# A change to a kernel

A Trainium2 kernel in Tile for eight cores. Each change is traced through the code before it is run; then its result is given, and at the end why.

## The inputs

From the reference program:

~~~python
kernel_name = 'mk_sandwich_d1_jaxref_r8_258cbe'
~~~

The reference program's inputs, by name, type and shape, before any split over the cores:

~~~text
L0_attn_x: bfloat16 [4, 1024, 256]
L0_attn_q_w: bfloat16 [256, 256]
L0_attn_k_w: bfloat16 [256, 256]
L0_attn_v_w: bfloat16 [256, 256]
L0_attn_q_b: bfloat16 [256]
L0_attn_k_b: bfloat16 [256]
L0_attn_v_b: bfloat16 [256]
L0_attn_out_w: bfloat16 [256, 256]
L0_attn_out_b: bfloat16 [256]
L0_ffn_ln1_w: bfloat16 [256]
L0_ffn_ln2_w: bfloat16 [256]
L0_ffn_Wq: bfloat16 [256, 256]
L0_ffn_Wk: bfloat16 [256, 256]
L0_ffn_Wv: bfloat16 [256, 256]
L0_ffn_Wo: bfloat16 [256, 256]
L0_ffn_A: bfloat16 [256, 16]
L0_ffn_B: bfloat16 [16, 1024]
L0_ffn_W_in_base: bfloat16 [1024, 256]
L0_ffn_W_up_base: bfloat16 [1024, 256]
L0_ffn_W_down: bfloat16 [256, 1024]
~~~

## The kernel

This version passes the check below. Parts that the changes do not touch are left out, as marked.

~~~python
import numpy as np
import concourse.tile as tile
import concourse.bass as bass
from concourse import mybir
from concourse.libnrt import PhysicalAddress, get_dma_mask_from_physical, logical_to_physical_core_id
F = mybir.ActivationFunctionType
A = mybir.AluOpType
X = mybir.AxisListType
f32, f16, bf16, i32 = mybir.dt.float32, mybir.dt.float16, mybir.dt.bfloat16, mybir.dt.int32
NEG = -1.0e30
MS = 64.0
GROUPS = [list(range(8))]
def input_shard_spec():
    return {"L0_attn_x": (("core_a", "core_b"), None, None)}
def _consts():
    perm = np.zeros((2, 128, 128), np.float16)
    mask = np.zeros((2, 64, 128), np.float32)
    for h in range(2):
        for i in range(64):
            perm[h, 64 * h + i, i] = 1
            perm[h, 64 * (1 - h) + i, 64 + i] = 1
        mask[h, :, :64] = np.where(np.arange(64)[None, :] <= np.arange(64)[:, None], 0.0, NEG)
        mask[h, :, 64:] = 0.0 if h == 1 else NEG
    mask = np.stack([np.tile(m.reshape(2, 32, 128).transpose(1, 0, 2), (4, 1, 1)) for m in mask])
    sel = np.zeros((128, 2, 64), np.float32)
    for p in range(128):
        for b in range(2):
            sel[p, b, 32 * b + p % 32] = 1
    r1 = np.zeros((128, 8, 32), np.float16)
    r2 = np.zeros((128, 8, 32), np.float16)
    fold = np.zeros((128, 128), np.float16)
    for h in range(8):
        for d in range(16):
            r1[h * 16 + d, h, d] = 1
            r2[h * 16 + d, h, d] = 1
            if d < 8:
                r1[h * 16 + d + 8, h, 16 + d] = -1
            else:
                r1[h * 16 + d - 8, h, 16 + d] = 1
    kc = np.zeros((128, 1), np.float32)
    for h in range(4):
        for d in range(16):
            fold[32 * h + d, 32 * h + d] = 1
            fold[32 * h + 16 + d, 32 * h + d] = 1
        kc[32 * h + 16: 32 * h + 18] = -MS
    shn = np.zeros((128, 128), np.float16)
    for h in range(4):
        shn[32 * h:32 * h + 32, 32 * h + 16] = 1.0 / 384
    inv = 1.0 / 10000.0 ** (np.arange(0, 16, 2, dtype=np.float32) / np.float32(16))
    fr = np.arange(1024, dtype=np.float32)[:, None] * inv.astype(np.float32)[None]
    emb = np.concatenate([fr, fr], -1).astype(np.float32)
    cs = np.concatenate([np.cos(emb), np.sin(emb)], -1).T.astype(np.float32)
    rope = np.tile(cs, (4, 1)).reshape(128, 8, 2, 64)
    return perm, mask, sel, r1.reshape(128, 256), r2.reshape(128, 256), fold, shn, kc, np.ascontiguousarray(rope)
def kernel(tc, ins, outs):
    nc = tc.nc
    out = outs[0]
    I = {k: v for k, v in ins.items()}
    PE, ACT, DVE, POOL = nc.tensor, nc.scalar, nc.vector, nc.gpsimd
    perm_n, mask_n, sel_n, r1_n, r2_n, fold_n, shn_n, kc_n, rope_n = _consts()
    perm_d = nc.inline_tensor(perm_n, name="c_perm")
    mask_d = nc.inline_tensor(mask_n, name="c_mask")
    sel_d = nc.inline_tensor(sel_n, name="c_sel")
    r1_d = nc.inline_tensor(r1_n, name="c_r1")
    r2_d = nc.inline_tensor(r2_n, name="c_r2")
    fold_d = nc.inline_tensor(fold_n, name="c_fold")
    shn_d = nc.inline_tensor(shn_n, name="c_shn")
    off_n = np.zeros((128, 1), np.float32)
    off_n[16::32] = -1.5 / 16
    off_d = nc.inline_tensor(off_n, name="c_off")
    kc_d = nc.inline_tensor(kc_n, name="c_kc")
    rope_d = nc.inline_tensor(rope_n, name="c_rope")
    id32_d = nc.inline_tensor(np.eye(128, dtype=np.float32), name="c_id32")
    from contextlib import ExitStack
    with ExitStack() as st:
        cp = st.enter_context(tc.sbuf_pool(name="cp", bufs=1))
        wp = st.enter_context(tc.sbuf_pool(name="wp", bufs=2))
        pp = st.enter_context(tc.sbuf_pool(name="pp", bufs=4))
        sp = st.enter_context(tc.sbuf_pool(name="sp", bufs=4))
        big = st.enter_context(tc.psum_pool(name="big", bufs=2))
        acc = st.enter_context(tc.psum_pool(name="acc", bufs=1))
        fil = st.enter_context(tc.psum_pool(name="fil", bufs=3))
        def C(shape, dt, name, tag=None):
            return cp.tile(shape, dt, name=name, tag=tag or name)
        def BIG(dt=f32, n=1024):
            return big.tile([128, n], dt, name="bg", tag="bg")
        acc_t = acc.tile([128, 2, 256], f32, name="acc_t")
        turn = {"acc": 0}
        def ACC():
            turn["acc"] ^= 1
            return acc_t[:, turn["acc"], :]
        def MIS(dt=f32):
            return fil.tile([128, 512 if dt == f32 else 1024], dt, name="fl", tag="fl")
        def evac(o, i, eng=None):
            if eng == "act":
                nc.scalar.copy(out=o, in_=i)
            else:
                nc.vector.tensor_copy(out=o, in_=i)
        pid = nc.sync.partition_id()
        pid_p = nc.gpsimd.partition_id()
        h = pid % 2
        x_d = I["L0_attn_x"]
        xall = C([128, 8, 256], bf16, "xall")
        xr = x_d[0].rearrange("(s p) d -> p s d", p=128)
        for q in range(4):
            nc.sync.dma_start(out=xall[:, 2 * q:2 * q + 2, :], in_=xr[:, 2 * q:2 * q + 2, :])
        wn = {}
        for nm in ["q", "k", "v", "out"]:
            t = C([128, 2, 256], bf16, "wn_" + nm)
            nc.scalar.dma_start(out=t[:], in_=I[f"L0_attn_{nm}_w"].rearrange("(c p) i -> p c i", p=128))
            wn[nm] = t
        r1 = C([128, 256], f16, "r1"); nc.sync.dma_start(out=r1[:], in_=r1_d[:, :])
        perm = C([128, 128], f16, "perm")
        nc.sync.dma_start(out=perm[:], in_=perm_d[bass.ds(h, 1), :, :].rearrange("a p c -> p (a c)"))
        ident = C([128, 128], f16, "ident"); nc.sync.dma_start(out=ident[:], in_=perm_d[0])
        identb = C([128, 128], bf16, "identb"); nc.vector.tensor_copy(out=identb[:], in_=ident[:])
        rope = C([128, 8, 2, 64], f32, "rope")
        nc.sync.dma_start(out=rope[:, :, 0, :], in_=rope_d[:, :, bass.ds(h, 1), :].rearrange("p s a i -> p s (a i)"))
        nc.sync.dma_start(out=rope[:, :, 1, :], in_=rope_d[:, :, bass.ds(1 - h, 1), :].rearrange("p s a i -> p s (a i)"))
        fold = C([128, 128], f16, "fold"); nc.sync.dma_start(out=fold[:], in_=fold_d[:, :])
        shn = C([128, 128], f16, "shn"); nc.sync.dma_start(out=shn[:], in_=shn_d[:, :])
        mhalf = C([128, 4], f32, "mhalf"); nc.gpsimd.memset(mhalf[:], -0.5)
        off = C([128, 1], f32, "off"); nc.sync.dma_start(out=off[:], in_=off_d[:, :])
        kc = C([128, 1], f32, "kc"); nc.sync.dma_start(out=kc[:], in_=kc_d[:, :])
        bqk = C([128, 2, 2], bf16, "bqk")
        nc.gpsimd.dma_start(out=bqk[:, 0, :], in_=I["L0_attn_q_b"].rearrange("(c p) -> p c", p=128))
        nc.gpsimd.dma_start(out=bqk[:, 1, :], in_=I["L0_attn_k_b"].rearrange("(c p) -> p c", p=128))
        brow = C([1, 2, 256], bf16, "brow")
        nc.gpsimd.dma_start(out=brow[0:1, 0, :], in_=I["L0_attn_v_b"].rearrange("(o d) -> o d", o=1))
        nc.gpsimd.dma_start(out=brow[0:1, 1, :], in_=I["L0_attn_out_b"].rearrange("(o d) -> o d", o=1))
        ones = C([1, 128], bf16, "ones"); nc.gpsimd.memset(ones[:], 1.0)
        id32 = C([128, 128], f32, "id32"); nc.sync.dma_start(out=id32[:], in_=id32_d[:, :])
        xown = C([128, 4, 256], bf16, "xown")
        xh = x_d[0].rearrange("(t s o i) d -> i s t o d", s=2, o=2, i=64)
        for s2 in range(2):
            nc.sync.dma_start(out=xown[64 * s2:64 * s2 + 64, :, :],
                              in_=xh[:, s2, :, bass.ds(h, 1), :].rearrange("i t a d -> i t (a d)"))
        r2 = C([128, 256], f16, "r2"); nc.sync.dma_start(out=r2[:], in_=r2_d[:, :])
        mask = C([128, 2, 128], bf16, "mask")
        nc.gpsimd.dma_start(out=mask[:], in_=mask_d[bass.ds(pid_p % 2, 1), :, :, :].rearrange("a p b c -> p (a b) c"))
        sel = C([128, 2, 64], bf16, "sel"); nc.gpsimd.dma_start(out=sel[:], in_=sel_d[:, :, :])
        for nm in ["Wq", "Wk", "Wv", "Wo"]:
            t = C([128, 2, 256], bf16, "wn_" + nm)
            nc.sync.dma_start(out=t[:], in_=I["L0_ffn_" + nm].rearrange("(c p) i -> p c i", p=128))
            wn[nm] = t
        am = C([128, 2, 16], bf16, "am")
        nc.sync.dma_start(out=am[:], in_=I["L0_ffn_A"].rearrange("(c p) r -> p c r", p=128))
        bm = C([128, 1024], bf16, "bm"); nc.gpsimd.memset(bm[:], 0.0)
        nc.sync.dma_start(out=bm[0:16, :], in_=I["L0_ffn_B"][:, :])
        lnw = C([128, 2, 2], bf16, "lnw")
        nc.gpsimd.dma_start(out=lnw[:, 0, :], in_=I["L0_ffn_ln1_w"].rearrange("(c p) -> p c", p=128))
        nc.gpsimd.dma_start(out=lnw[:, 1, :], in_=I["L0_ffn_ln2_w"].rearrange("(c p) -> p c", p=128))
        lnwf = C([128, 2, 2], f32, "lnwf"); nc.gpsimd.tensor_copy(out=lnwf[:], in_=lnw[:])
        win = C([128, 2, 8, 256], bf16, "win")
        for k, nm in enumerate(["W_in_base", "W_up_base"]):
            nc.sync.dma_start(out=win[:, k], in_=I["L0_ffn_" + nm].rearrange("(c p) i -> p c i", p=128))
        wdn = C([128, 2, 1024], bf16, "wdn")
        nc.sync.dma_start(out=wdn[:], in_=I["L0_ffn_W_down"].rearrange("(c p) i -> p c i", p=128))
        CH = ((0, 4), (4, 2), (6, 2))
        aown_x = [C([128, 128 * n + 16 * (c == 2)], f16, f"aown{c}") for c, (_, n) in enumerate(CH)]
        aoth_x = [C([128, 128 * n + 16 * (c == 2)], f16, f"aoth{c}") for c, (_, n) in enumerate(CH)]
        aoth_r = [C([128, 128 * n + 16 * (c == 2)], f16, f"aothr{c}") for c, (_, n) in enumerate(CH)]
        def chunk_view(ts):
            return [t[:, 0:128 * n].rearrange("p (c s i) -> p c s i", c=2, i=64) for t, (_, n) in zip(ts, CH)]
        aown, aoth, aoth2 = chunk_view(aown_x), chunk_view(aoth_x), chunk_view(aoth_r)
        flags = C([128, 4, 16], f32, "flags")
        good = C([1, 4], i32, "good")
        nc.gpsimd.memset(aown_x[2][:, 256:272], 0.0)
        gat = [C([128, 8, 256], bf16, f"gat{t}") for t in range(4)]
        yout = [C([128, 256], bf16, f"yout{t}") for t in range(4)]
        def rsqrt(y, v):
            n = v.shape[-1]
            b = sp.tile([128, 4], f32, name="rs_b", tag="rs_b")[:, 0:n]
            nc.vector.tensor_scalar(y.bitcast(i32), v.bitcast(i32), -0.5, 1597463007.0, A.mult, A.add)
            for it in range(2):
                nc.vector.tensor_tensor(b, y, y, A.mult)
                nc.vector.scalar_tensor_tensor(b, b, -0.5, v, A.mult, A.mult)
                nc.vector.scalar_tensor_tensor(y, b, 1.5, y, A.add, A.mult)
        def stats(mv, src):
            s6 = sp.tile([128, 6], f32, name="s6", tag="s6")
            nc.vector.bn_stats(s6[:], src)
            nc.vector.bn_aggr(mv, s6[:])
        def wtrans(src, rmat, name, eng, ln=None):
            w = C([128, 2, 512], bf16 if ln is None else f16, name)
            for ic in range(2):
                ps = MIS()
                for oc in range(2):
                    nc.tensor.matmul(ps[:, oc * 256:oc * 256 + 256], src[:, oc, ic * 128:ic * 128 + 128], rmat[:],
                                     start=True, stop=True)
                if ln is None:
                    evac(w[:, ic, :], ps[:, 0:512], eng)
                else:
                    nc.vector.tensor_scalar(w[:, ic, :], ps[:, 0:512], lnwf[:, ln, ic:ic + 1], None, A.mult)
            return w
        def wplain(src, name, eng, ln=None):
            w = C([128, 2, 256], bf16 if ln is None else f16, name)
            ps = MIS(bf16)
            for ic in range(2):
                for oc in range(2):
                    nc.tensor.transpose(ps[:, (ic * 2 + oc) * 128:(ic * 2 + oc + 1) * 128],
                                        src[:, oc, ic * 128:ic * 128 + 128], identb[:])
            if ln is None:
                evac(w[:].rearrange("p a b -> p (a b)"), ps[:, 0:512], eng)
            else:
                for ic in range(2):
                    nc.vector.tensor_scalar(w[:, ic, :], ps[:, ic * 256:ic * 256 + 256], lnwf[:, ln, ic:ic + 1], None,
                                            A.mult)
            return w
        wkT = wtrans(wn["k"], r1, "wkT", "act")
        wqT = wtrans(wn["q"], r1, "wqT", "act")
        bcol = C([128, 2, 4], f32, "bcol")
        ps = MIS()
        for j in range(2):
            for g in range(4):
                nc.tensor.matmul(ps[:, j * 4 + g:j * 4 + g + 1], r1[:, (g % 2) * 128:(g % 2) * 128 + 128],
                                 bqk[:, j, g // 2:g // 2 + 1], start=True, stop=True)
        evac(bcol[:].rearrange("p a b -> p (a b)"), ps[:, 0:8], "act")
        xnT = C([128, 2, 1024], f16, "xnT")
        mv = C([128, 8, 2], f32, "mv")
        rst = C([128, 8], f32, "rst")
        for half in range(2):
            for s in range(4 * half, 4 * half + 4):
                stats(mv[:, s, :], xall[:, s, :])
            hs_ = slice(4 * half, 4 * half + 4)
            va = sp.tile([128, 4], f32, name="va", tag="va")
            nc.vector.tensor_scalar(va[:], mv[:, hs_, 1], 1e-5, None, A.add)
            rsqrt(rst[:, hs_], va[:])
            for s in range(4 * half, 4 * half + 4):
                xn = wp.tile([128, 256], f16, name="xn", tag="xn", bufs=4)
                nc.vector.tensor_scalar(xn[:], xall[:, s, :], mv[:, s, 0:1], rst[:, s:s + 1], A.subtract, A.mult)
                if s % 2 == 0:
                    ps = MIS()
                for c in range(2):
                    nc.tensor.matmul(ps[:, c * 256 + (s % 2) * 128:c * 256 + (s % 2) * 128 + 128],
                                     xn[:, c * 128:c * 128 + 128], perm[:], start=True, stop=True)
                if s % 2 == 1:
                    evac(xnT[:, :, (s - 1) * 128:(s + 1) * 128],
# ... lines 238 to 242 left out
        V1 = V1f[:, :, 0:272].rearrange("p k (h d) -> p k h d", d=17)
        nc.gpsimd.memset(V1f[:, :, 272:288], 0.0)
        nc.gpsimd.memset(V1[:, :, :, 16:17], 1.0)
        xq = xnT[:].rearrange("p c (s o i) -> p c s o i", o=2, i=64)
        def rope_a(ps, bias, tab):
            t = wp.tile([128, 512], f16, name="rt", tag="rt", bufs=3)
            nc.vector.scalar_tensor_tensor(t[:], ps, bias, tab, A.add, A.mult)
            return t
        def rope_b(dst, t, shift, eng):
            if not shift:
                sq = wp.tile([128, 512], bf16, name="sq", tag="sq")
                nc.vector.tensor_tensor(sq[:], t[:], t[:], A.mult)
            p2 = MIS()[:]
            nc.tensor.matmul(p2, fold[:], t[:], start=True, stop=shift)
            if shift:
                if eng == "act":
                    nc.scalar.activation(dst, p2, F.Identity, bias=kc[:, 0:1])
                else:
                    nc.vector.tensor_scalar(dst, p2, kc[:, 0:1], None, A.add)
            else:
                nc.tensor.matmul(p2, shn[:], sq[:], start=False, stop=True)
                if eng == "act":
                    nc.scalar.activation(dst, p2, F.Identity, bias=off[:, 0:1])
                else:
                    nc.vector.tensor_scalar(dst, p2, off[:, 0:1], None, A.add)
        def projk(g, half, eng=None):
            T_ = {}
            def a():
                ps = MIS()
                for c in range(2):
                    nc.tensor.matmul(ps[:, 0:512], wkT[:, c, g * 128:g * 128 + 128],
                                     xnT[:, c, half * 512:half * 512 + 512], start=c == 0, stop=c == 1)
                T_["t"] = rope_a(ps[:, 0:512], bcol[:, 1, g:g + 1],
                                 rope[:].rearrange("p s o i -> p (s o i)")[:, half * 512:half * 512 + 512])
            def b():
                rope_b(K1[:, g, half * 512:half * 512 + 512], T_["t"], True, eng)
            return a, b
        def projq(g, eng=None):
            T_ = {}
            def a():
                ps = MIS()
                for c in range(2):
                    nc.tensor.matmul(ps[:, 0:512], wqT[:, c, g * 128:g * 128 + 128], xq[:, c, :, 0, :],
                                     start=c == 0, stop=c == 1)
                T_["t"] = rope_a(ps[:, 0:512], bcol[:, 0, g:g + 1], ropeq[:])
            def b():
                rope_b(Q1[:, g, :], T_["t"], False, eng)
            return a, b
        ropeq = C([128, 512], f32, "ropeq")
        nc.gpsimd.tensor_copy(out=ropeq[:].rearrange("p (s i) -> p s i", s=8), in_=rope[:, :, 0, :])
        def vproj1(kp, eng=None):
            ps = MIS()
            for k2 in range(2):
                kt = kp * 2 + k2
                for c in range(2):
                    nc.tensor.matmul(ps[:, k2 * 256:k2 * 256 + 256], xnT[:, c, kt * 128:kt * 128 + 128],
                                     wvT[:, c, :], start=c == 0, stop=False)
                nc.tensor.matmul(ps[:, k2 * 256:k2 * 256 + 256], ones[0:1, :], brow[0:1, 0, :],
                                 start=False, stop=True)
            evac(V1[:, kp * 2:kp * 2 + 2, :, 0:16],
                 ps[:, 0:512].rearrange("p (k h d) -> p k h d", k=2, d=16), eng)
        oT1, oT2 = {}, {}
        def warm(bg):
            nc.tensor.matmul(bg[:, 0:512], ident[:], xnT[:, 0, 0:512], start=True, stop=True)
        def attn1_units(cq, g, old=None):
            s0, ns = CH[cq]
            nq = ns * 64
            kpu = 512 // nq
            st_ = {}
            def unit(j):
                pts = []
                def S(p):
                    if j == 0 and p == 0:
                        st_["ac"] = ACC()
                        if g == 0 and old is None:
                            oT1[cq] = C([128, 4, nq], f32, f"oT1_{cq}")
                    bg = BIG()
                    if p == 0:
                        warm(bg)
                    for k in range(kpu):
                        kt = kpu * j + k
                        for r in (2 * p, 2 * p + 1):
                            nc.tensor.matmul(bg[:, (r % 2) * 512 + k * nq:(r % 2) * 512 + k * nq + nq],
                                             K1[32 * r:32 * r + 32, g, kt * 128:kt * 128 + 128],
                                             Q1[32 * r:32 * r + 32, g, s0 * 64:s0 * 64 + nq], start=True, stop=True)
                    pt = pp.tile([128, 1024], f16, name="p1", tag="p1")
                    nc.scalar.activation(pt[:], bg[:], F.Exp, scale=0.25)
                    pts.append(pt)
                def PV():
                    ac = st_["ac"]
                    for k in range(kpu):
                        kt = kpu * j + k
                        for r in range(4):
                            nc.tensor.matmul(ac[32 * r:32 * r + 32, 0:nq],
                                             V1f[:, kt, 17 * (4 * g + r):17 * (4 * g + r) + 32],
                                             pts[r // 2][:, (r % 2) * 512 + k * nq:(r % 2) * 512 + k * nq + nq],
                                             start=kt == 0, stop=kt == 7)
                    if kt == 7:
                        evac(oT1[cq][:, g, :], ac[:, 0:nq])
                return lambda: S(0), lambda: S(1), PV
            return [unit(j) for j in range(8 // kpu)]
        def normed_a(oT, t2, flag=None):
            ps = MIS()
# ... lines 346 to 348 left out
            if flag is not None:
                c1 = sp.tile([128, 16], f32, name="c1", tag="c1")
                nc.vector.tensor_scalar(c1[:], p4[:, :, 16], 0.01, None, A.is_ge)
                nc.vector.scalar_tensor_tensor(flag, p4[:, :, 16], 60000.0, c1[:], A.is_le, A.mult)
            rc = sp.tile([128, 16], f32, name="rc", tag="rc")
            nc.vector.reciprocal(rc[:], p4[:, :, 16])
            on = wp.tile([128, 256], f16, name="on", tag="on")
            nc.vector.tensor_tensor(on[:].rearrange("p (h d) -> p h d", d=16), p4[:, :, 0:16],
                                    rc[:].unsqueeze(2).to_broadcast([128, 16, 16]), A.mult)
            return on
        def normed_b(on, name):
            p2 = MIS(f16)
            for c in range(2):
                nc.tensor.transpose(p2[:, c * 128:c * 128 + 128], on[:, c * 128:c * 128 + 128], ident[:])
            ot = wp.tile([128, 2, 128], f16, name=name, tag=name)
            evac(ot[:].rearrange("p c q -> p (c q)"), p2[:, 0:256])
            return ot
        x1 = C([128, 4, 256], f32, "x1")
        hsn = C([128, 4, 256], f32, "hsn")
        def post1(cq, check=True):
            t0, nt = CH[cq][0] // 2, CH[cq][1] // 2
            P = {}
            def a():
                P["on"] = [normed_a(oT1[cq], t2, flags[:, t0 + t2, :] if check else None) for t2 in range(nt)]
            def a2():
                P["ot"] = [normed_b(P["on"][t2], f"ot1{t2}") for t2 in range(nt)]
            def b():
                P["ps"] = MIS()
                P["mv"] = sp.tile([128, 2, 2], f32, name="m1", tag="m1")
                for t2 in range(nt):
                    ps = P["ps"][:, t2 * 256:t2 * 256 + 256]
                    for c in range(2):
                        nc.tensor.matmul(ps, P["ot"][t2][:, c, :], woT[:, c, :], start=c == 0, stop=False)
                    nc.tensor.matmul(ps, ones[0:1, :], brow[0:1, 1, :], start=False, stop=True)
                for t2 in range(nt):
                    stats(P["mv"][:, t2, :], P["ps"][:, t2 * 256:t2 * 256 + 256])
                v = sp.tile([128, 2], f32, name="v1", tag="v1")
                r = sp.tile([128, 2], f32, name="r1", tag="r1")
                nc.vector.tensor_scalar(v[:, 0:nt], P["mv"][:, 0:nt, 1], 1e-5, None, A.add)
                rsqrt(r[:, 0:nt], v[:, 0:nt])
                m2 = sp.tile([128, 2, 2], f32, name="m2", tag="m2")
                for t2 in range(nt):
                    y = wp.tile([128, 256], f32, name="y1", tag="y1")
                    nc.vector.tensor_scalar(y[:], P["ps"][:, t2 * 256:t2 * 256 + 256], P["mv"][:, t2, 0:1],
                                            r[:, t2:t2 + 1], A.subtract, A.mult)
                    nc.vector.tensor_tensor(x1[:, t0 + t2, :], y[:], xown[:, t0 + t2, :], A.add)
                    stats(m2[:, t2, :], x1[:, t0 + t2, :])
                w = sp.tile([128, 2, 2], f32, name="w2", tag="w2")
                q = sp.tile([128, 2, 2], f32, name="q2", tag="q2")
                nc.vector.tensor_scalar(w[:, 0, 0:nt], m2[:, 0:nt, 1], 1e-5, None, A.add)
                nc.vector.tensor_scalar(w[:, 1, 0:nt], m2[:, 0:nt, 1], 1.0 + 1e-6, 1e-11, A.mult, A.add)
                if nt == 1:
                    nc.vector.tensor_copy(out=w[:, :, 1], in_=w[:, :, 0])
                rsqrt(q[:].rearrange("p a t -> p (a t)"), w[:].rearrange("p a t -> p (a t)"))
                P["rr"] = []
                for t2 in range(nt):
                    rr = wp.tile([128, 256], f16, name="rr", tag="rr")
                    nc.vector.tensor_scalar(rr[:], x1[:, t0 + t2, :], m2[:, t2, 0:1], q[:, 1, t2:t2 + 1], A.subtract,
                                            A.mult)
                    P["rr"].append(rr)
                for t2 in range(nt):
                    nc.gpsimd.tensor_scalar(hsn[:, t0 + t2, :], x1[:, t0 + t2, :], m2[:, t2, 0:1], q[:, 0, t2:t2 + 1],
                                            A.subtract, A.mult)
            def c():
                p2 = MIS(f16)
                for t2 in range(nt):
                    for cc_ in range(2):
                        o = cc_ * nt * 128 + t2 * 128
                        nc.tensor.transpose(p2[:, o:o + 128], P["rr"][t2][:, cc_ * 128:cc_ * 128 + 128], ident[:])
                evac(aown_x[cq][:, 0:256 * nt], p2[:, 0:256 * nt])
            def d():
                cf = sp.tile([128, 1], f32, name="cf", tag="cf")
                nc.vector.tensor_reduce(cf[:], flags[:].rearrange("p t h -> p (t h)"), X.X, A.add)
                nc.vector.tensor_copy(out=aown_x[2][:, 256:257], in_=cf[:])
            return [a, a2, b, c] + ([d] if check and cq == 2 else [])
        def decide():
            ps = MIS()
            for k, t in enumerate((aown_x[2], aoth_x[2])):
                nc.tensor.matmul(ps[0:1, 0:1], t[:, 256:257], onec[:, 0:1], start=k == 0, stop=k == 1)
            nc.vector.tensor_copy(out=good[0:1, 0:1], in_=ps[0:1, 0:1])
        def redo(cq):
            s0, ns = CH[cq]
            for r in range(4):
                nc.sync.dma_start(out=Q1[32 * r + 16:32 * r + 17, :, s0 * 64:(s0 + ns) * 64],
                                  in_=zero[0:1, :, 0:ns * 64])
            for a in range(2):
                for s4 in range(ns):
                    for r in range(4):
                        for b in range(2):
                            max_piece(cq, a, s4, r, b, Q1, K1)
                max_apply_a(cq, a, Q1)
                max_apply_b(cq, a, Q1)
            for g in range(4):
                for u in attn1_units(cq, g, oT1[cq]):
                    for f in u:
                        f()
            for f in post1(cq, False):
                f()
            swap(cq, 1)
        zero = C([1, 4, 256], f16, "zero"); nc.gpsimd.memset(zero[:], 0.0)
        onec = C([128, 1], f16, "onec"); nc.gpsimd.memset(onec[:], 1.0)
        K2 = C([128, 4, 8, 2, 64], f16, "K2")
        Q2 = C([128, 4, 512], f16, "Q2")
        Q2m = C([128, 4, 512], f16, "Q2m")
        Z = [C([128, 2, n, 128], f16, f"Z{c}") for c, (_, n) in enumerate(CH)]
        M = [C([128, 2, n, 4, 2], f32, f"M{c}") for c, (_, n) in enumerate(CH)]
        def proj2q(cq):
            s0, ns = CH[cq]
            nq = ns * 64
            gn = 512 // nq
            for gp in range(4 // gn):
                ps = MIS()
                for g2 in range(gn):
                    g = gn * gp + g2
                    for c in range(2):
                        nc.tensor.matmul(ps[:, g2 * nq:g2 * nq + nq], wq2T[:, c, g * 128:g * 128 + 128],
                                         aown[cq][:, c].rearrange("p s i -> p (s i)"), start=c == 0, stop=c == 1)
                evac(Q2[:, gn * gp:gn * gp + gn, s0 * 64:s0 * 64 + nq], ps[:].rearrange("p (g q) -> p g q", g=gn),
                     "act" if cq else None)
        def proj2k(cq, o, again=0):
            s0, ns = CH[cq]
            nq = ns * 64
            gn = 512 // nq
            src = (aown, (aoth, aoth2)[again])[o][cq]
            for gp in range(4 // gn):
                ps = MIS()
                for g2 in range(gn):
                    g = gn * gp + g2
                    for c in range(2):
                        nc.tensor.matmul(ps[:, g2 * nq:g2 * nq + nq], wk2T[:, c, g * 128:g * 128 + 128],
                                         src[:, c].rearrange("p s i -> p (s i)"), start=c == 0, stop=c == 1)
                k2o, k2i = K2[:, gn * gp:gn * gp + gn, s0:s0 + ns, o, :], ps[:].rearrange("p (g s i) -> p g s i", g=gn, i=64)
                if cq:
                    nc.scalar.activation(k2o, k2i, F.Identity, bias=kc[:, 0:1])
                else:
                    nc.vector.tensor_scalar(k2o, k2i, kc[:, 0:1], None, A.add)
        def proj2v(cq, again=0):
            s0, ns = CH[cq]
            for kp in range(0, ns, 2):
                ps = MIS()
                for k2 in range(2):
                    for o in range(2):
                        src = (aown, (aoth, aoth2)[again])[o][cq]
                        for c in range(2):
                            nc.tensor.matmul(ps[64 * o:64 * o + 64, k2 * 256:k2 * 256 + 256], src[:, c, kp + k2, :],
                                             wv2T[:, c, :], start=c == 0, stop=c == 1)
                evac(V2[:, s0 + kp:s0 + kp + 2, :, 0:16], ps[:].rearrange("p (k h d) -> p k h d", k=2, d=16),
                     "act" if cq else None)
        def max_piece(cq, a, s4, r, b, Q=None, K=None):
            s = CH[cq][0] + s4
            n = 512 if Q is not None else min((s + 1) * 128 - b * 512, 512)
            ps = MIS()
            diag = Q is None and s // 4 == b
            for half in range(2):
                g = 2 * a + half
                nc.tensor.matmul(ps[64 * half:64 * half + 64, 0:n],
                                 (Q2 if Q is None else Q)[32 * r:32 * r + 32, g, s * 64:s * 64 + 64],
                                 (K2[32 * r:32 * r + 32, g].rearrange("p s o i -> p (s o i)") if K is None else
                                  K[32 * r:32 * r + 32, g])[:, b * 512:b * 512 + n],
                                 start=True, stop=not diag)
                for q in range(2 if diag else 0):
                    nc.tensor.matmul(ps[64 * half:64 * half + 64, n - 128:n], sel[32 * r:32 * r + 32, q, :],
                                     mask[32 * r:32 * r + 32, q, :], start=False, stop=q == 1)
            nc.vector.tensor_reduce(M[cq][:, a, s4, r, b:b + 1], ps[:, 0:n], X.X, A.max)
        def max_apply_a(cq, a, Q=None):
            s0, ns = CH[cq]
            if s0 >= 4 or Q is not None:
                nc.vector.tensor_tensor(M[cq][:, a, :, :, 0], M[cq][:, a, :, :, 0], M[cq][:, a, :, :, 1], A.max)
            zz = Z[cq][:, a].rearrange("p s (r w) -> p s r w", w=32)
            nc.vector.tensor_scalar(zz[:, :, :, 16], M[cq][:, a, :, :, 0], 1.0 / MS, None, A.mult)
            nc.vector.scalar_tensor_tensor(zz[:, :, :, 17], M[cq][:, a, :, :, 0], 1.0 / MS, zz[:, :, :, 16], A.mult,
                                           A.subtract)
        def max_apply_b(cq, a, Q=None):
            s0, ns = CH[cq]
            nq = ns * 64
            for half in range(2):
                g = 2 * a + half
                ps = MIS()
                for s4 in range(ns):
                    nc.tensor.matmul(ps[:, s4 * 64:s4 * 64 + 64], Z[cq][64 * half:64 * half + 64, a, s4, :],
                                     ident[64 * half:64 * half + 64, 64 * half:64 * half + 64], start=True, stop=True)
                nc.vector.tensor_tensor((Q2m if Q is None else Q)[:, g, s0 * 64:s0 * 64 + nq], ps[:, 0:nq],
                                        (Q2 if Q is None else Q)[:, g, s0 * 64:s0 * 64 + nq], A.add)
        def maxes(cq):
            s0, ns = CH[cq]
            l0, l1 = [[lambda a=a, s4=s4, r=r, b=b: max_piece(cq, a, s4, r, b)
                       for s4 in range(ns) for b in range((s0 + s4) // 4 + 1) for r in range(4)] for a in range(2)]
            aa = [lambda a=a: max_apply_a(cq, a) for a in range(2)]
            ab = [lambda a=a: max_apply_b(cq, a) for a in range(2)]
            return l0 + aa[0:1] + l1[0:3] + ab[0:1] + l1[3:] + aa[1:], ab[1:]
        UN = {0: [[0, 1, 3], [2]], 1: [[0, 1, 2, 3], [4, 5]], 2: [[0, 1, 2, 3], [4, 5, 6, 7]]}
        def attn2_units(cq, g):
            s0_, ns = CH[cq]
            last = s0_ + ns
            st_ = {}
            def unit(ui):
                kts = UN[cq][ui]
                offs, tot, pts = [], 0, []
                for kt in kts:
                    s0 = max(kt, s0_)
                    offs.append((kt, tot, s0, (last - s0) * 64))
                    tot += (last - s0) * 64
                def S(p):
                    if ui == 0 and p == 0:
                        st_["ac"] = ACC()
                        if g == 0 and cq not in oT2:
                            oT2[cq] = C([128, 4, ns * 64], f32, f"oT2_{cq}")
                    bg = BIG()
                    for kt, o, s0, n in offs:
                        for r in (2 * p, 2 * p + 1):
                            nc.tensor.matmul(bg[:, (r % 2) * 512 + o:(r % 2) * 512 + o + n],
                                             K2[32 * r:32 * r + 32, g, kt].rearrange("p o i -> p (o i)"),
                                             Q2m[32 * r:32 * r + 32, g, s0 * 64:s0 * 64 + n],
                                             start=True, stop=kt < s0_)
                        for b in range(2 if kt >= s0_ else 0):
                            for r in (2 * p, 2 * p + 1):
                                c0 = (r % 2) * 512 + o + 32 * b
                                nc.tensor.matmul(bg[:, c0:c0 + 32], mask[32 * r:32 * r + 32, b, :],
                                                 sel[32 * r:32 * r + 32, 0, 0:32], start=False, stop=b == 1)
                    pt = pp.tile([128, 2, 512], f16, name="p2", tag="p1")
                    nc.scalar.activation(pt[:, :, 0:tot], bg[:].rearrange("p (h c) -> p h c", h=2)[:, :, 0:tot],
                                         F.Exp, scale=0.25)
                    pts.append(pt)
                def PV():
                    ac = st_["ac"]
                    fin = ui == len(UN[cq]) - 1
                    for kt, o, s0, n in offs:
                        c0 = (s0 - s0_) * 64
                        for r in range(4):
                            nc.tensor.matmul(ac[32 * r:32 * r + 32, c0:c0 + n],
                                             V2f[:, kt, 17 * (4 * g + r):17 * (4 * g + r) + 32],
                                             pts[r // 2][:, r % 2, o:o + n], start=kt == 0,
                                             stop=fin and kt == kts[-1])
                    if fin:
                        evac(oT2[cq][:, g, :], ac[:, 0:ns * 64], "act")
                return lambda: S(0), lambda: S(1), PV
            return [unit(u) for u in range(len(UN[cq]))]
        upT = [win[:, 0].bitcast(f16)] + [win[:, 1, 4 * k:4 * k + 4, :].bitcast(f16).rearrange("p a (b q) -> p (a b) q", b=2)
                                          for k in range(2)]
# ... lines 588 to 591 left out
        for t in prT:
            nc.gpsimd.memset(t[:], 0.0)
        def ffn(cq):
            s0, ns = CH[cq]
            nq = ns * 64
            nt = nq // 128
            hT = aown[cq]
            S_ = {}
            fn = 512 // nq
            def hv(c):
                return hT[:, c].rearrange("p s i -> p (s i)")
            def base(ps, k, fp, stop):
                for f2 in range(fn):
                    f = fn * fp + f2
                    for c in range(2):
                        nc.tensor.matmul(ps[:, f2 * nq:f2 * nq + nq], wiT[:, k, c, f * 128:f * 128 + 128], hv(c),
                                         start=c == 0, stop=stop and c == 1)
                    if not stop:
                        nc.tensor.matmul(ps[:, f2 * nq:f2 * nq + nq], bm[:, f * 128:f * 128 + 128], prT[cq][:],
                                         start=False, stop=True)
            def up(fp):
                ps = MIS()
                base(ps, 1, fp, True)
                evac(upT[cq][:, fn * fp:fn * fp + fn, :].rearrange("p f q -> p (f q)"), ps[:], "act")
            def pre():
                ps = MIS()
                for c in range(2):
                    nc.tensor.matmul(ps[0:16, 0:nq], am2[:, c, :], hv(c), start=c == 0, stop=c == 1)
                evac(haT[cq][:], ps[0:16, 0:nq], "act")
            def mod_a():
                S_["on"] = [normed_a(oT2[cq], t2) for t2 in range(nt)]
            def mod_b():
                S_["ot"] = [normed_b(S_["on"][t2], f"ot2{t2}") for t2 in range(nt)]
            def mod():
                ots = S_["ot"]
                ps = MIS()
                for t2 in range(nt):
                    for c in range(2):
                        nc.tensor.matmul(ps[0:16, t2 * 128:t2 * 128 + 128], wa[:, c, :], ots[t2][:, c, :],
                                         start=c == 0, stop=c == 1)
                th = wp.tile([16, 256], f32, name="th", tag="th")
                nc.scalar.activation(th[:, 0:nq], ps[0:16, 0:nq], F.Tanh)
                nc.vector.tensor_tensor(prT[cq][0:16, :], th[:, 0:nq], haT[cq][:], A.mult)
            def gate(fp):
                ps = MIS()
                base(ps, 0, fp, False)
                tg = wp.tile([128, 512], f32, name="tg", tag="tg")
                nc.scalar.activation(tg[:], ps[:], F.Tanh, scale=0.5)
                gg = wp.tile([128, 512], f16, name="gg", tag="gg", bufs=3)
                nc.vector.scalar_tensor_tensor(gg[:], tg[:], 1.0, ps[:], A.add, A.mult)
                (nc.vector if cq else nc.gpsimd).tensor_tensor(
                    aT[cq][:, fn * fp:fn * fp + fn, :].rearrange("p f q -> p (f q)"), gg[:],
                    upT[cq][:, fn * fp:fn * fp + fn, :].rearrange("p f q -> p (f q)"), A.mult)
            def down(t2):
                t = s0 // 2 + t2
                ps = MIS()
                for f in range(8):
                    nc.tensor.matmul(ps[:, 0:256], aT[cq][:, f, t2 * 128:t2 * 128 + 128], wdT[:, f, :],
                                     start=f == 0, stop=f == 7)
                y = wp.tile([128, 256], f32, name="y2", tag="y2")
                nc.vector.tensor_tensor(y[:], ps[:, 0:256], hsn[:, t, :], A.add)
                m3 = sp.tile([128, 2], f32, name="m3", tag="m3")
                stats(m3[:], y[:])
                r4_ = sp.tile([128, 1], f32, name="r4_", tag="r4_")
                v4_ = sp.tile([128, 1], f32, name="v4_", tag="v4_")
                nc.vector.tensor_scalar(v4_[:], m3[:, 1:2], 1e-5, None, A.add)
                rsqrt(r4_[:], v4_[:])
                nc.vector.tensor_scalar(y[:], y[:], m3[:, 0:1], r4_[:], A.subtract, A.mult)
                nc.vector.tensor_tensor(yout[t][:], y[:], x1[:, t, :], A.add)
                gather(t)
                store(t)
            return ([lambda fp=fp: up(fp) for fp in range(8 // fn)], [pre], [mod_a], [mod_b], [mod],
                    [lambda fp=fp: gate(fp) for fp in range(8 // fn)], [lambda t2=t2: down(t2) for t2 in range(nt)])
        for t in gat + aoth_x + aoth_r:
# ... lines 666 to 668 left out
        def phys(arm, rank):
            lg = arm.logical - arm.logical % 8 + rank
            return logical_to_physical_core_id(lg, arm.node_id_4 & 1, trn_type="TRN2")
        def swap(cq, again=0):
            to, k = (aoth_x, aoth_r)[again][cq], (cq, 7 + cq)[again]
            for arm in tc.SwitchCoreId([mybir.EngineType.Pool], n=512):
                me = arm.logical % 8
                dst = phys(arm, me ^ 1)
                pa = PhysicalAddress.from_phys(dst)
                mask_ = get_dma_mask_from_physical(arm.pa.phys, dst)
                cc.remote_dma(to[:], aown_x[cq][:], remote_sem=cc.sems[k], pid=pa.pnc, routing_id=pa.rid,
                              dma_engine_mask=mask_)
                inc = bin(get_dma_mask_from_physical(dst, arm.pa.phys)).count("1")
                cc.wait_inc(cc.sems[k], inc, acquire=[to[:]])
        def gather(t):
            for arm in tc.SwitchCoreId([mybir.EngineType.Pool], n=512):
                me = arm.logical % 8
                dst = phys(arm, 0)
                pa = PhysicalAddress.from_phys(dst)
                cc.remote_dma(gat[t][:, me, :], yout[t][:], remote_sem=cc.sems[3 + t], pid=pa.pnc,
                              routing_id=pa.rid, dma_engine_mask=get_dma_mask_from_physical(arm.pa.phys, dst))
                if me == 0:
                    inc = sum(bin(get_dma_mask_from_physical(phys(arm, r), dst)).count("1") for r in range(8))
                    cc.wait_inc(cc.sems[3 + t], inc, acquire=[gat[t][:]])
        orr = out.rearrange("b (t s o i) d -> t s i b o d", s=2, o=2, i=64)
        def store(t):
            for s2 in range(2):
                for b in range(4):
                    eng = nc.gpsimd if t == 3 and b % 2 else nc.sync
                    eng.dma_start(out=orr[t, s2, :, b, :, :], in_=gat[t][64 * s2:64 * s2 + 64, 2 * b:2 * b + 2, :])
        T = {}
        def weave(units, fillers, fine=False):
            n, m = 3 * len(units) - 2, len(fillers)
            done = 0
# ... lines 703 to 715 left out
        def flush():
            while pend:
                pend.pop()()
        def w_wo():
            nonlocal woT
            woT = wplain(wn["out"], "woT", None)
        def w_q2():
            nonlocal wq2T
            wq2T = wtrans(wn["Wq"], r2, "wq2T", None, 0)
        def w_k2():
            nonlocal wk2T
            wk2T = wtrans(wn["Wk"], r2, "wk2T", None, 0)
        def w_v2():
            nonlocal wv2T
            wv2T = wplain(wn["Wv"], "wv2T", None, 0)
        def w_a():
            nc.gpsimd.tensor_scalar(am2[:, 0, :], am[:, 0, :], lnwf[:, 1, 0:1], 0.1, A.mult, A.mult)
            nc.gpsimd.tensor_scalar(am2[:, 1, :], am[:, 1, :], lnwf[:, 1, 1:2], 0.1, A.mult, A.mult)
            ps = MIS()
            for c in range(2):
                for oc in range(2):
                    nc.tensor.matmul(ps[:, c * 16:c * 16 + 16], wn["Wo"][:, oc, c * 128:c * 128 + 128], am[:, oc, :],
                                     start=oc == 0, stop=oc == 1)
            evac(wa[:].rearrange("p a b -> p (a b)"), ps[:, 0:32])
        def w_in(k, c):
            ps = MIS(bf16)
            for f in range(8):
                nc.tensor.transpose(ps[:, f * 128:f * 128 + 128], win[:, k, f, c * 128:c * 128 + 128], identb[:])
            nc.vector.tensor_scalar(wiT[:, k, c, :], ps[:, 0:1024], lnwf[:, 1, c:c + 1], None, A.mult)
        def w_dn0():
            w_dn(0)
        def w_dn1():
            w_dn(1)
        def w_dn(c):
            ps = MIS(bf16)
            for f in range(8):
                nc.tensor.transpose(ps[:, f * 128:f * 128 + 128], wdn[:, c, f * 128:f * 128 + 128], identb[:])
            nc.vector.tensor_scalar(wdT[:, :, c * 128:c * 128 + 128], ps[:].rearrange("p (f q) -> p f q", f=8), 0.5, None,
                                    A.mult)
# ... lines 755 to 766 left out
        def pj(g):
            (a0, b0), (a1, b1), (qa, qb) = projk(g, 0), projk(g, 1), projq(g)
            return [a0, a1, b0, qa, b1, qb]
# ... lines 770 to 773 left out
        def p2(cq, which):
            return {"q": [lambda: proj2q(cq)], "k0": [lambda: proj2k(cq, 0)], "k1": [lambda: proj2k(cq, 1)],
                    "v": [lambda: proj2v(cq)]}[which]
# ... lines 777 to 801 left out
        def tail(us, *more):
            weave(us, *more)
            flush()
            for f in a2 + b2 + c2 + G2 + D2:
                f()
        def late_units():
            return [u for g in (2, 3) for u in attn2_units(2, g)]
# ... lines 809 to 831 left out
~~~

## The check

Each version is built for the chip and then run in the instruction-level simulator with its race detector on. The run must end, and the outputs must be finite and agree with the reference within bounds. A version can fail by a data race, a semaphore race, a deadlock, NaN or inf, wrong values, a read of memory that it has not written, or a refusal by the build. The simulator fills memory that was never written with NaN and refuses most reads of bytes that still belong to an earlier tile. Tile gives a tile its slot at its first write; tiles of one tag take their slots in the order in which the code first writes them, while other ready work may be reordered; a deadlock over slots is found when the kernel is built. The race detector takes semaphore waits and drains, with what follows from them, as order. Queue order serves between TensorE's matmuls and transposes, except in the row-tile case below; on another engine it does not order a compute instruction's write after an earlier compute instruction's read, whatever the distance. It also counts as data races, when nothing orders them, two engines on one PSUM bank and 32-partition quadrant, reads included; two matmuls from different row tiles of one tiling mode into one bank and quadrant; and two Pool instructions in which different Q7 cores both read or both write the same 16 partitions, the cores being counted from each operand's start partition. A wait on an engine's compute instruction covers its earlier compute instructions. Most reads of SBUF or PSUM bytes last written under another tensor's name are refused, padding included.

## Change 1, to the kernel above

~~~diff
--- before.py
+++ after.py
@@ -21,6 +21,10 @@
             perm[h, 64 * (1 - h) + i, 64 + i] = 1
         mask[h, :, :64] = np.where(np.arange(64)[None, :] <= np.arange(64)[:, None], 0.0, NEG)
         mask[h, :, 64:] = 0.0 if h == 1 else NEG
+    maskf = np.concatenate([mask, np.zeros((2, 64, 128), np.float32)], 1)
+    hm = np.zeros((128, 4), np.float32)
+    for p in range(128):
+        hm[p, p // 32] = 1
     mask = np.stack([np.tile(m.reshape(2, 32, 128).transpose(1, 0, 2), (4, 1, 1)) for m in mask])
     sel = np.zeros((128, 2, 64), np.float32)
     for p in range(128):
@@ -51,15 +55,17 @@
     emb = np.concatenate([fr, fr], -1).astype(np.float32)
     cs = np.concatenate([np.cos(emb), np.sin(emb)], -1).T.astype(np.float32)
     rope = np.tile(cs, (4, 1)).reshape(128, 8, 2, 64)
-    return perm, mask, sel, r1.reshape(128, 256), r2.reshape(128, 256), fold, shn, kc, np.ascontiguousarray(rope)
+    return maskf, hm, perm, mask, sel, r1.reshape(128, 256), r2.reshape(128, 256), fold, shn, kc, np.ascontiguousarray(rope)
 def kernel(tc, ins, outs):
     nc = tc.nc
     out = outs[0]
     I = {k: v for k, v in ins.items()}
     PE, ACT, DVE, POOL = nc.tensor, nc.scalar, nc.vector, nc.gpsimd
-    perm_n, mask_n, sel_n, r1_n, r2_n, fold_n, shn_n, kc_n, rope_n = _consts()
+    maskf_n, hm_n, perm_n, mask_n, sel_n, r1_n, r2_n, fold_n, shn_n, kc_n, rope_n = _consts()
     perm_d = nc.inline_tensor(perm_n, name="c_perm")
     mask_d = nc.inline_tensor(mask_n, name="c_mask")
+    maskf_d = nc.inline_tensor(maskf_n, name="c_maskf")
+    hm_d = nc.inline_tensor(hm_n, name="c_hm")
     sel_d = nc.inline_tensor(sel_n, name="c_sel")
     r1_d = nc.inline_tensor(r1_n, name="c_r1")
     r2_d = nc.inline_tensor(r2_n, name="c_r2")
@@ -138,6 +144,9 @@
         r2 = C([128, 256], f16, "r2"); nc.sync.dma_start(out=r2[:], in_=r2_d[:, :])
         mask = C([128, 2, 128], bf16, "mask")
         nc.gpsimd.dma_start(out=mask[:], in_=mask_d[bass.ds(pid_p % 2, 1), :, :, :].rearrange("a p b c -> p (a b) c"))
+        maskf = C([128, 128], bf16, "maskf")
+        nc.gpsimd.dma_start(out=maskf[:], in_=maskf_d[bass.ds(pid_p % 2, 1), :, :].rearrange("a p c -> p (a c)"))
+        hm = C([128, 4], f32, "hm"); nc.sync.dma_start(out=hm[:], in_=hm_d[:, :])
         sel = C([128, 2, 64], bf16, "sel"); nc.gpsimd.dma_start(out=sel[:], in_=sel_d[:, :, :])
         for nm in ["Wq", "Wk", "Wv", "Wo"]:
             t = C([128, 2, 256], bf16, "wn_" + nm)
@@ -450,6 +459,10 @@
         K2 = C([128, 4, 8, 2, 64], f16, "K2")
         Q2 = C([128, 4, 512], f16, "Q2")
         Q2m = C([128, 4, 512], f16, "Q2m")
+        Qp = [[t.bitcast(f16).rearrange("p (r g q) -> p r g q", r=4, g=2) for t in
+               (xall[:].rearrange("p s d -> p (s d)"), rope[:].rearrange("p s a i -> p (s a i)"))]] + [
+              [t.bitcast(f16).rearrange("p (r g q) -> p r g q", r=4, g=4)] for t in
+              (xall[:].rearrange("p s d -> p (s d)"), rope[:].rearrange("p s a i -> p (s a i)"))]
         Z = [C([128, 2, n, 128], f16, f"Z{c}") for c, (_, n) in enumerate(CH)]
         M = [C([128, 2, n, 4, 2], f32, f"M{c}") for c, (_, n) in enumerate(CH)]
         def proj2q(cq):
@@ -465,6 +478,13 @@
                                          aown[cq][:, c].rearrange("p s i -> p (s i)"), start=c == 0, stop=c == 1)
                 evac(Q2[:, gn * gp:gn * gp + gn, s0 * 64:s0 * 64 + nq], ps[:].rearrange("p (g q) -> p g q", g=gn),
                      "act" if cq else None)
+            for r in range(4):
+                if cq == 0:
+                    for a in range(2):
+                        nc.vector.tensor_scalar(Qp[0][a][:, r], Q2[:, 2 * a:2 * a + 2, s0 * 64:s0 * 64 + nq], hm[:, r:r + 1],
+                                                None, A.mult)
+                else:
+                    nc.vector.tensor_scalar(Qp[cq][0][:, r], Q2[:, :, s0 * 64:s0 * 64 + nq], hm[:, r:r + 1], None, A.mult)
         def proj2k(cq, o, again=0):
             s0, ns = CH[cq]
             nq = ns * 64
@@ -501,14 +521,17 @@
             diag = Q is None and s // 4 == b
             for half in range(2):
                 g = 2 * a + half
-                nc.tensor.matmul(ps[64 * half:64 * half + 64, 0:n],
-                                 (Q2 if Q is None else Q)[32 * r:32 * r + 32, g, s * 64:s * 64 + 64],
-                                 (K2[32 * r:32 * r + 32, g].rearrange("p s o i -> p (s o i)") if K is None else
-                                  K[32 * r:32 * r + 32, g])[:, b * 512:b * 512 + n],
-                                 start=True, stop=not diag)
-                for q in range(2 if diag else 0):
-                    nc.tensor.matmul(ps[64 * half:64 * half + 64, n - 128:n], sel[32 * r:32 * r + 32, q, :],
-                                     mask[32 * r:32 * r + 32, q, :], start=False, stop=q == 1)
+                if Q is None:
+                    q_ = Qp[0][a][:, r, half] if cq == 0 else Qp[cq][0][:, r, g]
+                    nc.tensor.matmul(ps[64 * half:64 * half + 64, 0:n], q_[:, s4 * 64:s4 * 64 + 64],
+                                     K2[:, g].rearrange("p s o i -> p (s o i)")[:, b * 512:b * 512 + n],
+                                     start=True, stop=not diag)
+                else:
+                    nc.tensor.matmul(ps[64 * half:64 * half + 64, 0:n], Q[32 * r:32 * r + 32, g, s * 64:s * 64 + 64],
+                                     K[32 * r:32 * r + 32, g, b * 512:b * 512 + n], start=True, stop=True)
+                if diag:
+                    nc.tensor.matmul(ps[64 * half:64 * half + 64, n - 128:n], identb[:, 0:64], maskf[:], start=False,
+                                     stop=True)
             nc.vector.tensor_reduce(M[cq][:, a, s4, r, b:b + 1], ps[:, 0:n], X.X, A.max)
         def max_apply_a(cq, a, Q=None):
             s0, ns = CH[cq]
~~~

### Trace

1. The hunks in order.
 - `_consts`: adds `maskf` (2,128,128) and `hm` (128,4), built before `mask` is restacked.
 - Return and unpack: two names are put in front, in the same order on both sides.
 - Two inline tensors, `c_maskf` and `c_hm`.
 - Two SBUF tiles: `maskf` [128,128] bf16 by a Pool DMA, `hm` [128,4] f32 by a sync DMA.
 - `Qp`: f16 views on `xall` and `rope`, no new tile.
 - `proj2q`: adds DVE multiplies into `Qp`.
 - `max_piece`: contracts over 128 partitions with `Qp`, and makes one mask matmul instead of two. PSUM tag `fl` is unchanged, and so is every semaphore the code names.

2. Constants. `mask` is (2,64,128) when `maskf` is formed, and concatenating zeros on axis 1 gives (2,128,128). `hm[p, p // 32] = 1` is a selector of 32-row heads. The tuple begins `maskf, hm, perm` on both sides. The `maskf` DMA casts f32 to bf16; the Trainium skill's DMA page ties casts to GpSimd, and this one is on `nc.gpsimd`. The source `[bass.ds(pid_p % 2, 1), :, :]` rearranged to `p (a c)` is [128,128], matching the tile. `hm` is f32 to f32, so the sync queue is legal. Both tiles have unique tags in `cp` and are fully written.

3. View shapes. `xall` is 8*256 = 2048 bf16 per partition, 4096 bytes. As f16 that is 2048 = 4*2*256 for chunk 0, or 4*4*128 for chunks 1 and 2. `rope` is 8*2*64 = 1024 f32, also 4096 bytes, hence 2048 f16. The list is `[[xall, rope]] + [[xall], [rope]]`, so `Qp[0][a]`, `Qp[1][0]` and `Qp[2][0]` all exist. The f32-to-f16 bitcast changes element size; the code's other printed bitcasts keep it. Does the builder scale the last dim? The printed lines do not show it; the operand is one contiguous row, so the bytes allow it. This stays a small build risk.

4. The writes in `proj2q`. Chunk 0, r=0, a=0: `Qp[0][0][:, 0]` is [128,2,256] from `Q2[:, 0:2, 0:256]`, equal. The last, r=3, a=1, is `Q2[:, 2:4, 0:256]`. Chunk 1: [128,4,128] from `Q2[:, :, 256:384]`; chunk 2 from 384:512. `hm[:, r:r+1]` is a [P,1] fp32 scalar against f16 input and output, and all operands start at partition 0, so no quadrant mismatch arises. Q2 comes from the `evac` just above (DVE for chunk 0, ACT otherwise) over all four groups: for chunk 0 gn=2, gp in 0,1; for the others gn=4, gp=0. Tile orders those reads.

5. Are old contents of `xall` and `rope` still wanted? `xall` is read by `stats` and the `xn` tensor_scalar only; the residual uses `xown`. `rope` is read by `rope_a` in `projk` and copied to `ropeq` on Pool. `proj2q(0)` uses `aown[0]`, which follows attention 1 of chunk 0 over all four g, hence all of K1 and Q1. So each old read precedes the overwrite in data flow. DVE write after DVE read also has a chain: `xn` goes to TensorE, whose results lead to the Q2 evacuation that DVE must wait for; `rt` does the same through the fold matmul. The Pool copy to `ropeq` feeds Q1. The race on the old reads closes. `redo` takes Q1 and K1, not rope.

6. The matmul. Piece (cq=0,a=0,s4=0,r=0,b=0): n = 128, `q_` is `Qp[0][0][:, 0, half]`, [128,256], sliced 0:64; stationary [128,64], moving [128,128], output partitions 0-63 then 64-127. Middle, cq=1, s4=1, b=1: s=5, n = 768-512 = 256. Last, cq=2, s4=1, b=1: s=7, n=512, one bank. Rows outside head r are zeros in `q_`, times K2 rows there. Is K2 finite on all 128 rows? Both evacuations write all partitions with `kc`, whose values are 0 or -64, and columns stop at chunk s's end. Zero times finite adds nothing, so the score equals the old 32-row one. Rows 16 and 17 of Q2 are zero since `r2` fills only d below 16, so -64 does not enter.

7. Mask. `identb[:, 0:64]` selects rows 0-63 of `maskf`, giving `mask[h]` on output rows 0-63 of either half. The earlier `sel` pair rebuilt the same rows in two 32-row parts. Columns n-128:n are slot s, with o=0 first, as mask's columns 0-63 are. It uses `start=False`; TensorE program order follows the `start=True` write that set those bits, so it adds. The bits are per quadrant by the Trainium skill's PSUM page; half 1 starts at quadrant 2, so its first write clears nothing of half 0. Both matmuls use all 128 rows, so no two row tiles meet in the bank. f16 pairs with f16 and bf16 with bf16. NEG in bf16 is finite, and the maximum always includes an unmasked own diagonal.

8. Buffer reuse between chunks. `Qp[1][0]` covers `Qp[0][0]`, and `Qp[2][0]` covers `Qp[0][1]`. If `proj2q(1)` is traced before the a=0 pieces of `maxes(0)` are, those pieces read chunk 1 data: finite and wrong, since Tile orders by trace order. All piece reads lie in the first list returned by `maxes`; the list left for later is only `ab[1:]`, which reads Z and Q2. So deferring that part is harmless. Where the first list sits relative to `p2(1, "q")` is in the left-out schedule. Chunks 1 and 2 do not overlap each other, so only chunk 0 needs early completion. This suspicion does not close from the print.

9. Does the write after PE reads hang? It needs no pool slot: both tiles are in `cp` with one tag each. DVE waits on earlier TensorE reads, which need only earlier-traced work. No cycle. `ps` slots in `proj2q` are evacuated before the multiplies and not held by them.

10. Space. Growth is 256 bytes plus 16, perhaps padded. The pool total cannot be formed with K1, Q1, V1, wiT and others unprinted; the reuse of `xall` and `rope` hints that space is tight, a small risk.

11. Weighing. Arithmetic, shapes, PSUM rules and first writes hold. The riskiest access is the chunk 1 write over `Qp[0][0]`; its cross-engine ordering is Tile's, and the return statement of `maxes` keeps all piece reads in the first part, but the schedule is unseen. A pass is forecast, with wrong values as the main alternative and a build refusal behind it.

Verdict before the run: it passes the check (chance of passing: 74 in 100).

### Result

The version passed the check.

## Why change 1 passed

A near version produced NaN or inf:

~~~text
concourse.bass_interp.WorkerFailure: Worker process crashed during simulation: 1 (exit code 1), 2 (exit code 1), 3 (exit code 1), 4 (exit code 1), 7 (exit code 1), 8 (exit code 1)
Worker 1 raised bass_rust.NonfiniteError: dt.float32@bg_4150_set:[[1024, 128], [1, 1024]]_acted has 9 nonfinite elements, 0.006866455078125%
(The other workers' errors are in this exception's `raised`, and on stderr.)
~~~

From that version to this one (the hunks that bear on the fault; 2 others are left out):

~~~diff
--- before.py
+++ after.py
@@ -22,4 +22,8 @@
         mask[h, :, :64] = np.where(np.arange(64)[None, :] <= np.arange(64)[:, None], 0.0, NEG)
         mask[h, :, 64:] = 0.0 if h == 1 else NEG
+    maskf = np.concatenate([mask, np.zeros((2, 64, 128), np.float32)], 1)
+    hm = np.zeros((128, 4), np.float32)
+    for p in range(128):
+        hm[p, p // 32] = 1
     mask = np.stack([np.tile(m.reshape(2, 32, 128).transpose(1, 0, 2), (4, 1, 1)) for m in mask])
     sel = np.zeros((128, 2, 64), np.float32)
@@ -139,4 +145,7 @@
         mask = C([128, 2, 128], bf16, "mask")
         nc.gpsimd.dma_start(out=mask[:], in_=mask_d[bass.ds(pid_p % 2, 1), :, :, :].rearrange("a p b c -> p (a b) c"))
+        maskf = C([128, 128], bf16, "maskf")
+        nc.gpsimd.dma_start(out=maskf[:], in_=maskf_d[bass.ds(pid_p % 2, 1), :, :].rearrange("a p c -> p (a c)"))
+        hm = C([128, 4], f32, "hm"); nc.sync.dma_start(out=hm[:], in_=hm_d[:, :])
         sel = C([128, 2, 64], bf16, "sel"); nc.gpsimd.dma_start(out=sel[:], in_=sel_d[:, :, :])
         for nm in ["Wq", "Wk", "Wv", "Wo"]:
@@ -451,4 +460,8 @@
         Q2 = C([128, 4, 512], f16, "Q2")
         Q2m = C([128, 4, 512], f16, "Q2m")
+        Qp = [[t.bitcast(f16).rearrange("p (r g q) -> p r g q", r=4, g=2) for t in
+               (xall[:].rearrange("p s d -> p (s d)"), rope[:].rearrange("p s a i -> p (s a i)"))]] + [
+              [t.bitcast(f16).rearrange("p (r g q) -> p r g q", r=4, g=4)] for t in
+              (xall[:].rearrange("p s d -> p (s d)"), rope[:].rearrange("p s a i -> p (s a i)"))]
         Z = [C([128, 2, n, 128], f16, f"Z{c}") for c, (_, n) in enumerate(CH)]
         M = [C([128, 2, n, 4, 2], f32, f"M{c}") for c, (_, n) in enumerate(CH)]
@@ -466,4 +479,11 @@
                 evac(Q2[:, gn * gp:gn * gp + gn, s0 * 64:s0 * 64 + nq], ps[:].rearrange("p (g q) -> p g q", g=gn),
                      "act" if cq else None)
+            for r in range(4):
+                if cq == 0:
+                    for a in range(2):
+                        nc.vector.tensor_scalar(Qp[0][a][:, r], Q2[:, 2 * a:2 * a + 2, s0 * 64:s0 * 64 + nq], hm[:, r:r + 1],
+                                                None, A.mult)
+                else:
+                    nc.vector.tensor_scalar(Qp[cq][0][:, r], Q2[:, :, s0 * 64:s0 * 64 + nq], hm[:, r:r + 1], None, A.mult)
         def proj2k(cq, o, again=0):
             s0, ns = CH[cq]
@@ -495,6 +515,4 @@
                 evac(V2[:, s0 + kp:s0 + kp + 2, :, 0:16], ps[:].rearrange("p (k h d) -> p k h d", k=2, d=16),
                      "act" if cq else None)
-        maskf = C([128, 128], bf16, "maskf"); nc.gpsimd.memset(maskf[:], 0.0)
-        self_ = C([128, 64], bf16, "self_"); nc.gpsimd.memset(self_[:], 0.0)
         def max_piece(cq, a, s4, r, b, Q=None, K=None):
             s = CH[cq][0] + s4
@@ -504,11 +522,15 @@
             for half in range(2):
                 g = 2 * a + half
-                nc.tensor.matmul(ps[64 * half:64 * half + 64, 0:n],
-                                 (Q2 if Q is None else Q)[:, g, s * 64:s * 64 + 64],
-                                 (K2[:, g].rearrange("p s o i -> p (s o i)") if K is None else
-                                  K[:, g])[:, b * 512:b * 512 + n],
-                                 start=True, stop=not diag)
+                if Q is None:
+                    q_ = Qp[0][a][:, r, half] if cq == 0 else Qp[cq][0][:, r, g]
+                    nc.tensor.matmul(ps[64 * half:64 * half + 64, 0:n], q_[:, s4 * 64:s4 * 64 + 64],
+                                     K2[:, g].rearrange("p s o i -> p (s o i)")[:, b * 512:b * 512 + n],
+                                     start=True, stop=not diag)
+                else:
+                    nc.tensor.matmul(ps[64 * half:64 * half + 64, 0:n], Q[32 * r:32 * r + 32, g, s * 64:s * 64 + 64],
+                                     K[32 * r:32 * r + 32, g, b * 512:b * 512 + n], start=True, stop=True)
                 if diag:
-                    nc.tensor.matmul(ps[64 * half:64 * half + 64, n - 128:n], self_[:], maskf[:], start=False, stop=True)
+                    nc.tensor.matmul(ps[64 * half:64 * half + 64, n - 128:n], identb[:, 0:64], maskf[:], start=False,
+                                     stop=True)
             nc.vector.tensor_reduce(M[cq][:, a, s4, r, b:b + 1], ps[:, 0:n], X.X, A.max)
         def max_apply_a(cq, a, Q=None):
~~~

The easiest place to break is the maximum in `max_piece`, which now contracts over all 128 partitions, four 32-row heads at once. `nc.vector.tensor_scalar(Qp[cq][0][:, r], ... hm[:, r:r + 1], None, A.mult)`, and its chunk 0 form, keep only head r, since `hm[p, p // 32] = 1`. K2 is finite, so the other rows add zero and the score is that of the old 32-row slice. The mask holds too: `identb[:, 0:64]` copies rows 0-63 of the loaded `maskf` onto the diagonal.

The near version passed `Q2[:, g, ...]` and `K2[:, g]` whole, with `self_` and `maskf` set to 0.0 by memset. Each r then got the sum of four heads' scores, unmasked. Subtracting that maximum does not bound a single head's score, so `F.Exp` in `attn2_units` can overflow. The message fits: 9 nonfinite elements of 1024 × 128 in an activated `bg` tile. That the chunk is one of attention 2 is likely, as the message names only the tag, and attention 1 takes maxima from `max_piece` only in `redo`.

The deciding rule comes from the code: the shift must bound a single head's score, as that head's own maximum does.

The shared storage holds because all piece reads stand in the first list that `maxes` returns; the schedule placing it before `p2(1, "q")` is left out.

On a chip. No chip run of this version is shown, and a pass in the simulator leaves that open.

The trace in hindsight. Step 6 decided it, with step 7 for the mask. Step 3's doubt over the f32-to-f16 bitcast of `rope`, step 8's over the unseen schedule and step 10's over space are settled for this checker by the passing run: the views build, chunk 0's pieces are not spoiled by the chunk 1 write, and the 256 plus 16 bytes fit. Steps 5 and 8 leaned on left-out lines. The trace named no certain second fault.

To carry over. When a matmul on a 32-row slice is widened to all 128 partitions, check that one operand is exactly zero outside the wanted rows and the other finite there, and that any mask operand really holds the mask.
